# Coalesced stores of the split Q/K parts, and initialisation of the ones rows and columns spread over two engines

A Trainium2 kernel in raw Bass, reviewed for correctness before it was run.

## The reference

~~~python
import numpy as np
import jax
import jax.numpy as jnp
def _softmax(x, axis=-1):
    return jax.nn.softmax(x, axis=axis)
def _gelu(x):
    return jax.nn.gelu(x, approximate=True)
def _silu(x):
    return jax.nn.silu(x)
def _sigmoid(x):
    return jax.nn.sigmoid(x)
def _layernorm(x, axis=-1, eps=1e-05):
    m = jnp.mean(x, axis=axis, keepdims=True)
    v = jnp.var(x, axis=axis, keepdims=True)
    return (x - m) / jnp.sqrt(v + eps)
def _scatter_add(tgt, idx, src, axis=0):
    return tgt.at[idx].add(src)
def _segment_sum(src, seg, n):
    return jax.ops.segment_sum(src, seg, n)
kernel_name = 'mk_seq_postln_d1_jaxref_r8_438e2a'
def setup_inputs(seed: int=0):
    np.random.seed(seed)
    _w = jnp.asarray
    def _L0_attn_setup():
        import jax, jax.numpy as jnp
        import numpy as np
        import math
        B, T, DIM, NH = (2, 256, 256, 16)
        HD = DIM // NH
        def rotate_half(x):
            h = x.shape[-1] // 2
            return jnp.concatenate([-x[..., h:], x[..., :h]], axis=-1)
        def rope_tables(t_len, rot_dim, base=10000.0, dtype=jnp.float32):
            inv_freq = 1.0 / base ** (jnp.arange(0, rot_dim, 2, dtype=dtype) / rot_dim)
            t = jnp.arange(t_len, dtype=dtype)
            ang = jnp.einsum('i,j->ij', t, inv_freq)
            return (jnp.sin(ang), jnp.cos(ang))
        def apply_rope(q, k, sin, cos):
            h = q.shape[-1] // 2
            q1, q2 = (q[..., :h], q[..., h:])
            k1, k2 = (k[..., :h], k[..., h:])
            sin = sin[None, None]
            cos = cos[None, None]
            q1r = q1 * cos + rotate_half(q1) * sin
            k1r = k1 * cos + rotate_half(k1) * sin
            return (jnp.concatenate([q1r, q2], axis=-1), jnp.concatenate([k1r, k2], axis=-1))
        key = jax.random.key(seed)
        ks = jax.random.split(key, 5)
        s = 1.0 / math.sqrt(DIM)
        return {'x': jax.random.normal(ks[0], (B, T, DIM), jnp.float32), 'wq': jax.random.normal(ks[1], (DIM, DIM), jnp.float32) * s, 'wk': jax.random.normal(ks[2], (DIM, DIM), jnp.float32) * s, 'wv': jax.random.normal(ks[3], (DIM, DIM), jnp.float32) * s, 'wo': jax.random.normal(ks[4], (DIM, DIM), jnp.float32) * s}
    _L0_attn_in = _L0_attn_setup()
    def _L0_ffn_setup():
        import jax, jax.numpy as jnp
        import numpy as np
        HIDDEN = 256
        INTER = 1024
        B, S = (4, 128)
        def _qmatmul(x, w_int8, scale):
            y = jnp.einsum('bsh,ho->bso', x, w_int8.astype(x.dtype))
            return y * scale
        key = jax.random.key(seed)
        ks = jax.random.split(key, 7)
        x = jax.random.normal(ks[0], (B, S, HIDDEN), dtype=jnp.float32)
        w_gate = jax.random.randint(ks[1], (HIDDEN, INTER), -128, 128, dtype=jnp.int32).astype(jnp.int8)
        w_up = jax.random.randint(ks[2], (HIDDEN, INTER), -128, 128, dtype=jnp.int32).astype(jnp.int8)
        w_down = jax.random.randint(ks[3], (INTER, HIDDEN), -128, 128, dtype=jnp.int32).astype(jnp.int8)
        s_gate = jax.random.uniform(ks[4], (INTER,), dtype=jnp.float32) * 0.02 + 0.001
        s_up = jax.random.uniform(ks[5], (INTER,), dtype=jnp.float32) * 0.02 + 0.001
        s_down = jax.random.uniform(ks[6], (HIDDEN,), dtype=jnp.float32) * 0.02 + 0.001
        return {'x': x, 'w_gate': w_gate, 'w_up': w_up, 'w_down': w_down, 's_gate': s_gate, 's_up': s_up, 's_down': s_down}
    _L0_ffn_in = _L0_ffn_setup()
    _d = {'L0_attn_x': _L0_attn_in['x'], 'L0_attn_wq': _L0_attn_in['wq'], 'L0_attn_wk': _L0_attn_in['wk'], 'L0_attn_wv': _L0_attn_in['wv'], 'L0_attn_wo': _L0_attn_in['wo'], 'L0_ffn_w_gate': _L0_ffn_in['w_gate'], 'L0_ffn_w_up': _L0_ffn_in['w_up'], 'L0_ffn_w_down': _L0_ffn_in['w_down'], 'L0_ffn_s_gate': _L0_ffn_in['s_gate'], 'L0_ffn_s_up': _L0_ffn_in['s_up'], 'L0_ffn_s_down': _L0_ffn_in['s_down']}
    _x0 = _d['L0_attn_x']
    _d['L0_attn_x'] = jax.random.normal(jax.random.fold_in(jax.random.key(seed), 1), (4, 1024, 256), dtype=_x0.dtype)
    del _x0
    return _d
def reference(L0_attn_x, L0_attn_wq, L0_attn_wk, L0_attn_wv, L0_attn_wo, L0_ffn_w_gate, L0_ffn_w_up, L0_ffn_w_down, L0_ffn_s_gate, L0_ffn_s_up, L0_ffn_s_down):
    def _L0_attn_ref(x, wq, wk, wv, wo):
        import jax, jax.numpy as jnp
        import numpy as np
        import math
        B, T, DIM, NH = (2, 256, 256, 16)
        HD = DIM // NH
        def rotate_half(x):
            h = x.shape[-1] // 2
            return jnp.concatenate([-x[..., h:], x[..., :h]], axis=-1)
        def rope_tables(t_len, rot_dim, base=10000.0, dtype=jnp.float32):
            inv_freq = 1.0 / base ** (jnp.arange(0, rot_dim, 2, dtype=dtype) / rot_dim)
            t = jnp.arange(t_len, dtype=dtype)
            ang = jnp.einsum('i,j->ij', t, inv_freq)
            return (jnp.sin(ang), jnp.cos(ang))
        def apply_rope(q, k, sin, cos):
            h = q.shape[-1] // 2
            q1, q2 = (q[..., :h], q[..., h:])
            k1, k2 = (k[..., :h], k[..., h:])
            sin = sin[None, None]
            cos = cos[None, None]
            q1r = q1 * cos + rotate_half(q1) * sin
            k1r = k1 * cos + rotate_half(k1) * sin
            return (jnp.concatenate([q1r, q2], axis=-1), jnp.concatenate([k1r, k2], axis=-1))
        b, t, c = x.shape
        def proj(w):
            return (x @ w.T).reshape(b, t, NH, HD).transpose(0, 2, 1, 3)
        q, k, v = (proj(wq), proj(wk), proj(wv))
        sin, cos = rope_tables(t, HD, dtype=x.dtype)
        q, k = apply_rope(q, k, sin, cos)
        att = jnp.einsum('bhqd,bhkd->bhqk', q, k) * (1.0 / math.sqrt(HD))
        att = jax.nn.softmax(att, axis=-1)
        y = jnp.einsum('bhqk,bhkd->bhqd', att, v)
        y = y.transpose(0, 2, 1, 3).reshape(b, t, c)
        return y @ wo.T
    def _L0_ffn_ref(x, w_gate, w_up, w_down, s_gate, s_up, s_down):
        import jax, jax.numpy as jnp
        import numpy as np
        HIDDEN = 256
        INTER = 1024
        B, S = (4, 128)
        def _qmatmul(x, w_int8, scale):
            y = jnp.einsum('bsh,ho->bso', x, w_int8.astype(x.dtype))
            return y * scale
        gate = jax.nn.silu(_qmatmul(x, w_gate, s_gate))
        up = _qmatmul(x, w_up, s_up)
        fuse = gate * up
        return _qmatmul(fuse, w_down, s_down)
    x = L0_attn_x
    x = _layernorm(x + _L0_attn_ref(x, L0_attn_wq, L0_attn_wk, L0_attn_wv, L0_attn_wo), axis=-1)
    x = _layernorm(x + _L0_ffn_ref(x, L0_ffn_w_gate, L0_ffn_w_up, L0_ffn_w_down, L0_ffn_s_gate, L0_ffn_s_up, L0_ffn_s_down), axis=-1)
    return x
_drawn_inputs = setup_inputs
def setup_inputs(seed=0):
    import zlib
    import numpy as np
    out = dict(_drawn_inputs(seed))
    spreads = {}
    factors = {}
    for name, (base, spread) in spreads.items():
        noise = np.random.default_rng([zlib.crc32(name.encode()), seed]).standard_normal(out[name].shape)
        drawn = base * np.exp(spread * noise) if base else spread * noise
        out[name] = jnp.asarray(drawn.astype(out[name].dtype))
    for name, factor in factors.items():
        out[name] = (out[name] * factor).astype(out[name].dtype)
    return out
~~~

## The kernel before

This version passed the check below.

Parts that the change does not touch are left out, as marked.

~~~python
import concourse.bass as bass
from concourse import mybir
from contextlib import ExitStack
def build_attention_ffn_block(nc, x_nat, x_cols, w_qkv, w_out, rope_cos, rope_sin,
                              w_gate, w_up, w_down, s_gate, s_up, s_down, out):
    fp32, fp32r, bf16, i8 = mybir.dt.float32, mybir.dt.float32r, mybir.dt.bfloat16, mybir.dt.int8
    ALU, ACT, AX = mybir.AluOpType, mybir.ActivationFunctionType, mybir.AxisListType
    ds = bass.ds
    P = 128
    TOKENS, C = x_nat.shape
    BATCH = 4
    T = TOKENS // BATCH
    NH, HD = 16, 16
    HALF = HD // 2
    INTER = 4 * w_gate.shape[1]
    KC = C // P
    NB = 512
    CH = NB
    CHUNKS = TOKENS // CH
    TPC = CH // P
    G = 4
    GROUPS = BATCH * NH // G
    GPB = NH // G
    KT = T // P
    QC = T // CH
    PARTS = 3
    TERMS_Q, TERMS_K = (0, 0, 1, 0, 2, 1), (0, 1, 0, 2, 0, 1)
    NT = len(TERMS_Q)
    STACK = NT * HD
    SHIFT = STACK + PARTS
    SCALE = float(HD) ** -0.5
    OT = INTER // P
    EPS = 1e-5
    STEPS = 4 * KT
    BODIES = GROUPS // 2
    LEAD = 24
    MPC = G * TPC
    MPG = QC * MPC
    EPC = KT * G
    FIRST_T = MPC + 2
    q_parts = nc.dram_tensor("q_parts", [BATCH * C, PARTS, T], bf16).ap()
    k_parts = nc.dram_tensor("k_parts", [BATCH * C, PARTS, T], bf16).ap()
    y_raw = nc.dram_tensor("y_raw", [BATCH * C, T], fp32).ap()
    row_sums = nc.dram_tensor("row_sums", [BATCH * NH, T], fp32).ap()
    row_rinv = nc.dram_tensor("row_rinv", [BATCH * NH, T], fp32).ap()
    ctx = ExitStack()
    with ctx:
        def sb_in(stack, name, shape, dt):
            return stack.enter_context(nc.sbuf_tensor(name, shape, dt))
        def sb(name, shape, dt):
            return sb_in(ctx, name, shape, dt)
        def sem(name):
            return ctx.enter_context(nc.semaphore(name))
# ... lines 54 to 64 left out
        with ExitStack() as late:
            f_hi = [sb_in(late, f"f_hi{s}", [P, OT, CH], fp32r) for s in range(2)]
            f_lo = [sb_in(late, f"f_lo{s}", [P, OT, CH], fp32r) for s in range(2)]
        q_stack = [sb(f"q_stack{p}", [SHIFT, QC, G, CH], bf16) for p in range(2)]
        k_stack = [sb(f"k_stack{p}", [SHIFT, G, T], bf16) for p in range(2)]
        v_ones = [sb(f"v_ones{p}", [P, KT, G, 2 * HD], fp32) for p in range(2)]
        with ExitStack() as raw:
            w_raw = sb_in(raw, "w_raw", [P, KC, 8 * P], fp32)
# ... lines 73 to 76 left out
        mx_parts = sb("mx_parts", [P, P], bf16)
        mx_rows = sb("mx_rows", [PARTS * MPC, P], bf16)
        o_sb = sb("o_sb", [P, 2, CH], fp32)
        w8_sb = sb("w8_sb", [P, 3, KC * INTER // 4], mybir.dt.int32)
        with ExitStack() as p1:
# ... lines 82 to 90 left out
            rest = sb_in(p1, "rest", [P, 4, CH], fp32)
            parts = sb_in(p1, "parts", [P, 4, PARTS, CH], bf16)
        sums_sb = sb("sums_sb", [P, BATCH, NH * T // P], fp32)
        y_in = sb("y_in", [P, KC, CH], fp32)
# ... lines 95 to 111 left out
        ps = ctx.enter_context(nc.psum_tensor("ps", [P, 8 * NB], fp32))
# ... lines 113 to 118 left out
        first_mx_t = bank[4 + 2 * ((FIRST_T + 1) % 2)].bitcast(bf16)
        mx_part = [mx_parts[:, k * MPC:(k + 1) * MPC] for k in range(PARTS)]
        ad_ps = ps[:, 0:2 * NB]
        b_ps = ps[:, 2 * NB:4 * NB]
# ... lines 123 to 137 left out
        v_copied = proj_read[6:]
        parts_stored = [sem(f"parts_stored{a}") for a in range(4)]
        consts_done, ident0 = sem("consts_done"), sem("ident0")
        k_loaded = [sem(f"k_loaded{p}") for p in range(2)]
        q_loaded = [[sem(f"q_loaded{p}_{qc}") for qc in range(QC)] for p in range(2)]
        ones_done = sem("ones_done")
        v_ready = sem("v_ready")
        mscore_full = sem("mscore_full")
        mscore_free = [sem(f"mscore_free{k}") for k in range(2)]
# ... lines 147 to 150 left out
        pv_done, pv_free = sem("pv_done"), sem("pv_free")
        o_stored = [sem(f"o_stored{p}") for p in range(2)]
        sums_loaded = [sem(f"sums_loaded{k}") for k in range(2)]
        rinv_stored = [sem(f"rinv_stored{k}") for k in range(2)]
        rinv_done = sem("rinv_done")
        y_loaded, y_normed = sem("y_loaded"), sem("y_normed")
        a_done, attn_read = sem("a_done"), sem("attn_read")
        ln_step = [sem(f"ln_step{k}") for k in range(2)]
        var_ready = [sem(f"var_ready{k}") for k in range(2)]
        rstd_ready = [sem(f"rstd_ready{k}") for k in range(2)]
        x1_ready = sem("x1_ready")
        b_done, x1t_hi_done, x1t_ready = sem("b_done"), sem("x1t_hi_done"), sem("x1t_ready")
        ffn_cast = sem("ffn_cast")
        g_full, u_full = sem("g_full"), sem("u_full")
        silu_done = [sem(f"silu_done{k}") for k in range(2)]
        fused_done = [sem(f"fused_done{k}") for k in range(2)]
        f_hi_done = sem("f_hi_done")
        f_lo_done = [sem(f"f_lo_done{k}") for k in range(2)]
        d_done, down_read = sem("d_done"), sem("down_read")
        out_ready, out_stored = sem("out_ready"), sem("out_stored")
        START = 1
        from_start = [*proj_read[:2], *proj_read[3:5], *v_copied, *rest_done, *lo_done, *rope_added, *parts_stored,
                      score_full, pv_done, pv_free, *o_stored, *silu_done,
                      *fused_done, d_done, down_read, *f_lo_done, out_stored]
        PARTS_STORE = 16 * PARTS
        STACK_LOAD = 16 * NT
        SHIFT_LOAD = 16
        O_STORE = 16 * (G + 1)
        Y_LOAD = 16 * (KC + KC + 1)
        w_piece = [slice(0, 3 * P), slice(3 * P, 6 * P), slice(6 * P, 8 * P)]
        block = ctx.enter_context(nc.Block())
        @block.sync
        def _(sp):
            def load_x(n, s):
                sp.dma_start(x_raw[:, s, :, :],
                             x_cols.rearrange("(k p) t -> p k t", p=P)[:, :, ds(n * CH, CH)])\
                  .then_inc(x_loaded[s], 16)
            def load_w(n):
                sp.dma_start(w_raw[:, :, w_piece[n]], w_qkv.rearrange("(k p) n -> p k n", p=P)[:, :, w_piece[n]])\
                  .then_inc(w_loaded[n], 16)
            load_x(0, 0)
            load_w(0)
            sp.dma_start(cos_sb[:, :], rope_cos).then_inc(tables_loaded, 16)
            sp.dma_start(sin_sb[:, :], rope_sin).then_inc(tables_loaded, 16)
            load_w(1)
            load_w(2)
            load_x(1, 1)
            for n, w in enumerate((w_gate, w_up)):
                sp.dma_start(w8_sb[:, n, :].rearrange("p (k o) -> p k o", k=KC),
# ... lines 200 to 206 left out
            def load_k(g, p, terms=range(NT)):
                k_rows = k_parts[ds(g * G * HD, G * HD), :, :].rearrange("(h d) part t -> d part h t", d=HD)
                for n in terms:
                    sp.dma_start(k_stack[p][n * HD:(n + 1) * HD, :, :], k_rows[:, TERMS_K[n], :, :])\
                      .then_inc(k_loaded[p], 16)
            def load_q(g, p, qc, terms=range(NT)):
                q_rows = q_parts[ds(g * G * HD, G * HD), :, qc * CH:(qc + 1) * CH]\
                    .rearrange("(h d) part t -> d part h t", d=HD)
                for n in terms:
                    sp.dma_start(q_stack[p][n * HD:(n + 1) * HD, qc, :, :], q_rows[:, TERMS_Q[n], :, :])\
                      .then_inc(q_loaded[p][qc], 16)
            def load_shift(c, rc):
                p, qc = (rc // QC) % 2, rc % QC
                sp.wait_ge(mx_copied, c + 1)
                sp.dma_start(q_stack[p][STACK:SHIFT, qc, :, :].rearrange("a h q -> a (h q)"), mx_rows[:, :])\
                  .then_inc(shift_loaded, 16)
            def phase1(i, last, load_first=False):
                for s in range(2):
                    n = 2 * i + s
                    if not last:
                        sp.wait_ge(x_loaded[0], 16)
                        sp.wait_ge(x_lo_done, n + 1)
                        load_x(n + 2, s)
                    for a in (1, 0, 3, 2):
                        if load_first and a != 2:
                            third = (1, 0, 3).index(a)
                            terms = range(NT // 3 * third, NT // 3 * (third + 1))
                            if s == 0:
                                load_k(0, 0, terms)
                            load_q(0, 0, s, terms)
                        if last and s == 1 and a == 0:
                            load_shift(0, 0)
                        dst = (q_parts if a < 2 else k_parts)
                        rows = dst[ds(i * C, C), :, s * CH:(s + 1) * CH]\
                            .rearrange("(h j d) part t -> j h d part t", j=2, d=HALF)[a % 2]
                        sp.wait_ge(x_loaded[0], 16)
                        sp.wait_ge(lo_done[a], START + n + 1)
                        for part in range(PARTS):
                            sp.dma_start(rows[:, :, part, :], parts[:, a, part, :])\
                              .then_inc(parts_stored[a], 16)
            with sp.Fori(0, BATCH - 2) as i:
                phase1(i, False)
            for a in range(4):
                sp.wait_ge(parts_stored[a], START + PARTS_STORE * QC)
            phase1(BATCH - 2, False, True)
            phase1(BATCH - 1, True)
            def store_o(i, k):
                c, p, qc = 4 * i + k, k % 2, k % QC
                g = 2 * i + k // QC
                sp.wait_ge(x_loaded[0], 16)
                sp.wait_ge(pv_free, START + c + 1)
                for h in range(G):
                    sp.dma_start(y_raw[ds(g * G * HD + h * HD, HD), qc * CH:(qc + 1) * CH],
                                 o_sb[2 * HD * h:2 * HD * h + HD, p, :]).then_inc(o_stored[p], 16)
                sp.dma_start(row_sums[ds(g * G, G), qc * CH:(qc + 1) * CH],
                             o_sb[HD:P:2 * HD, p, :]).then_inc(o_stored[p], 16)
            load_q(1, 1, 0)
            for a in range(4):
                sp.wait_ge(parts_stored[a], START + PARTS_STORE * CHUNKS)
            def invert_sums(batch, count):
                for b in range(batch, batch + count):
                    sp.dma_start(sums_sb[:, b, :], row_sums[b * NH:(b + 1) * NH, :]
                                 .rearrange("r (a t) -> (r a) t", a=P // NH)).then_inc(sums_loaded[b // 3], 16)
                sp.wait_ge(rinv_done, batch + count)
# ... lines 271 to 285 left out
            def phase2(i, last):
                sp.wait_ge(x_loaded[0], 16)
                sp.wait_ge(score_full, START + 2 * QC * EPC * i)
                load_k(2 * i + 1, 1)
                load_q(2 * i + 1, 1, 1)
                load_shift(4 * i + 1, 1)
                if not last:
                    sp.wait_ge(x_loaded[0], 16)
                    sp.wait_ge(score_full, START + 2 * QC * EPC * i + EPC)
                    load_q(2 * i + 2, 0, 0)
                store_o(i, 0)
                load_shift(4 * i + 2, 2)
                if not last:
                    sp.wait_ge(x_loaded[0], 16)
                    sp.wait_ge(score_full, START + 2 * QC * EPC * i + QC * EPC)
                    load_k(2 * i + 2, 0)
                    load_q(2 * i + 2, 0, 1)
# ... lines 303 to 309 left out
                if not last:
                    sp.wait_ge(x_loaded[0], 16)
                    sp.wait_ge(score_full, START + 2 * QC * EPC * i + (QC + 1) * EPC)
                    load_q(2 * i + 3, 1, 0)
                    load_shift(4 * i + 4, 4)
# ... lines 315 to 344 left out
        def _(pe):
            def max_scores(i, r, half):
# ... lines 347 to 350 left out
                ins = nc.tensor.matmul(mscore[r % 2][:, half * NB:(half + 1) * NB],
                                       q_stack[p][0:STACK, qc, h, qt * P:(qt + 1) * P],
                                       k_stack[p][0:STACK, h, half * NB:(half + 1) * NB],
                                       start=True, stop=True)
                if half == 1:
# ... lines 356 to 404 left out
                        if first is not None:
                            first_maxima(first + 6 + v)
            with pe.Fori(0, BATCH - 2) as i:
                phase1(i)
            pe.wait_ge(consts_done, 2)
            phase1(BATCH - 2, (None, 0))
            phase1(BATCH - 1, (LEAD // 3, 2 * LEAD // 3))
            def scores(t, rt, h):
                p, qc, kt = (rt // (QC * KT)) % 2, (rt // KT) % QC, rt % KT
                pe.wait_ge(exp_done[h % 2], 2 * t + h // 2)
                nc.tensor.matmul(score[h % 2], k_stack[p][0:SHIFT, h, kt * P:(kt + 1) * P],
                                 q_stack[p][0:SHIFT, qc, h, :],
                                 start=True, stop=True).then_inc(score_full, 1)
            def times_v(t, rt):
                p, kt = (rt // (QC * KT)) % 2, rt % KT
                for k in range(2):
                    pe.wait_ge(exp_done[k], 2 * (t + 1))
                for h in range(G):
                    ins = nc.tensor.matmul(pv[2 * HD * h:2 * HD * (h + 1), :], v_ones[p][:, kt, h, :],
                                           probs[:, rt % 2, h, :], start=(kt == 0), stop=(kt == KT - 1),
                                           skip_group_check=True)
                ins.then_inc(pv_done, 1)
            for b in range(8):
                pe.wait_ge(proj_read[b], START + CHUNKS)
            pe.wait_ge(ones_done, 4)
            pe.wait_ge(shift_loaded, SHIFT_LOAD)
            for h in range(G):
                scores(0, 0, h)
            def phase2(i, last):
                for j in range(STEPS):
                    t = STEPS * i + j
                    if (j + 1) % KT == 0 and not (last and j == STEPS - 1):
                        pe.wait_ge(shift_loaded, SHIFT_LOAD * (4 * i + (j + 1) // KT + 1))
                    r = 2 * j + LEAD
                    ahead = not (last and r >= 2 * MPG)
                    behind = not (last and j == STEPS - 1)
                    if ahead and r % MPC == 0:
                        p, qc = (r // MPG) % 2, (r // MPC) % QC
                        if qc == 0:
                            pe.wait_ge(k_loaded[p], STACK_LOAD * (i + 1 + (r // MPG) // 2))
                        pe.wait_ge(q_loaded[p][qc], STACK_LOAD * (i + 1 + (r // MPG) // 2))
                    for h, halves in enumerate((((0, 0),), ((0, 1), (1, 0)), ((1, 1),), ())):
                        if behind:
                            scores(t + 1, j + 1, h)
                        if ahead:
                            for u, half in halves:
                                max_scores(i, r + u, half)
                    if j % KT == 0:
                        pe.wait_ge(pv_free, START + 4 * i + j // KT)
                    if j % (QC * KT) == 0:
                        pe.wait_ge(v_ready, 2 * i + j // (QC * KT) + 1)
                    times_v(t, j)
                    if j % KT == 4 and not (last and j == STEPS - 4):
                        transpose_max(4 * i + j // KT + 1, mx_t)
            with pe.Fori(0, BODIES - 1) as i:
                phase2(i, False)
            phase2(BODIES - 1, True)
            for k in range(2):
                pe.wait_ge(exp_done[k], GROUPS * QC * EPC // 2)
                pe.wait_ge(mscore_free[k], GROUPS * MPG // 2)
            pe.wait_ge(pv_free, START + GROUPS * QC)
            pe.wait_ge(mx_copied, GROUPS * QC)
            pe.wait_ge(ffn_cast, 3)
            def attn_out(m):
# ... lines 469 to 528 left out
        def _(act):
# ... lines 530 to 538 left out
            def phase1(i, last):
                for s in range(2):
                    n = 2 * i + s
                    def high_plain(side):
                        a, b = 2 * side + 1, 3 * side + 2
                        act.wait_ge(proj_done, 8 * n + b + 1)
                        act.wait_ge(parts_stored[a], START + PARTS_STORE * n)
                        nc.scalar.activation(parts[:, a, 0, :], p1_bank[b], ACT.Copy).then_inc(hi_done[a], 1)
                    def high_rotated(side):
                        a = 2 * side
                        act.wait_ge(rope_added[side], START + n + 1)
                        act.wait_ge(parts_stored[a], START + PARTS_STORE * n)
                        nc.scalar.activation(parts[:, a, 0, :], roped[:, side, :], ACT.Copy)\
                          .then_inc(hi_done[a], 1)
                    def copy_v(v):
# ... lines 554 to 559 left out
                    def middle(a):
                        act.wait_ge(rest_done[a], START + n + 1)
                        nc.scalar.activation(parts[:, a, 1, :], rest[:, a, :], ACT.Copy).then_inc(mid_done[a], 1)
                    high_plain(0)
                    high_rotated(0)
# ... lines 565 to 584 left out
            def phase2(i, last):
                for j in range(STEPS):
                    t = STEPS * i + j
                    if not (last and j == STEPS - 1):
                        act.wait_ge(pv_done, START + t)
                        exps(t + 1, j + 1)
                    if j % KT == KT - 1:
                        k = j // KT
                        act.wait_ge(pv_done, START + t + 1)
                        act.wait_ge(o_stored[k % 2], START + O_STORE * (2 * i + k // 2))
# ... lines 595 to 619 left out
            act.wait_ge(ffn_loaded, 16 * 7)
            x1t_high(0, 0)
            first_half(0, 0)
            def phase3(n, s, left):
                silu_gate(n, 4)
                silu_gate(n, 5)
                fused_high(n, s, 4)
                silu_gate(n, 6)
                fused_high(n, s, 5)
                if left > 0:
                    x1t_high(n + 1, 1 - s)
                fused_high(n, s, 6)
                silu_gate(n, 7)
                fused_high(n, s, 7)
                if left > 0:
                    act.wait_ge(d_done, START + n)
                    first_half(n + 1, 1 - s)
            with act.Fori(0, CHUNKS // 2 - 1) as i:
                for s in range(2):
                    phase3(2 * i + s, s, 2)
            for s in range(2):
                phase3(CHUNKS - 2 + s, s, 1 - s)
        @block.vector
        def _(dve):
            for p in range(2):
                nc.vector.memset(k_stack[p][STACK:SHIFT, :, :], 1.0).then_inc(ones_done, 1)
                nc.vector.memset(v_ones[p][:, :, :, :], 1.0).then_inc(ones_done, 1)
            for n in range(3):
                dve.wait_ge(w_hi_done, n + 1)
                nc.vector.tensor_tensor(w_lo[:, :, w_piece[n]], w_raw[:, :, w_piece[n]],
                                        w_hi[:, :, w_piece[n]].bitcast(fp32), ALU.subtract).then_inc(w_lo_done, 1)
            dve.wait_ge(tables_loaded, 32)
            def row_max(i, r):
                dve.wait_ge(mscore_full, 2 * MPG * i + r + 1)
                nc.vector.tensor_reduce(out=mx[:, (r // MPC) % 2, r % MPC:r % MPC + 1], in_=mscore[r % 2],
                                        axis=AX.X, op=ALU.max).then_inc(mscore_free[r % 2], 1)
            def split_max(c, rc):
                m = mx[:, rc % 2, :]
                for k in range(2):
                    dve.wait_ge(mscore_free[k], MPC // 2 * (c + 1))
                nc.vector.tensor_scalar(mx_part[0], m, -1.0, None, ALU.mult).then_inc(mx_step, 1)
                dve.wait_ge(mx_step, 3 * c + 1)
                nc.vector.scalar_tensor_tensor(out=mx_rest[:, :], in0=m, scalar=-1.0, in1=mx_part[0],
                                               op0=ALU.mult, op1=ALU.subtract).then_inc(mx_step, 1)
                dve.wait_ge(mx_step, 3 * c + 2)
                nc.vector.tensor_copy(mx_part[1], mx_rest[:, :]).then_inc(mx_step, 1)
                dve.wait_ge(mx_step, 3 * c + 3)
                nc.vector.tensor_tensor(mx_part[2], mx_rest[:, :], mx_part[1], ALU.subtract)\
                  .then_inc(mx_split, 1)
            def copy_rows(c, src):
                dve.wait_ge(mx_transposed, c + 1)
                dve.wait_ge(shift_loaded, SHIFT_LOAD * c)
                nc.vector.tensor_copy(mx_rows[:, :], src[0:PARTS * MPC, 0:P]).then_inc(mx_copied, 1)
            def phase1(i, maxima=(None, None)):
                for s in range(2):
                    n = 2 * i + s
                    cols = slice(s * CH, (s + 1) * CH)
                    def rope(side):
                        b = 3 * side
                        dve.wait_ge(proj_done, 8 * n + b + 2)
                        dve.wait_ge(rope_added[side], START + n)
                        nc.vector.tensor_tensor(rope_a[:, side, :], p1_bank[b], cos_sb[:, cols], ALU.mult)\
                          .then_inc(proj_read[b], 1)
                        nc.vector.tensor_tensor(rope_r[:, side, :], p1_bank[b + 1], sin_sb[:, cols], ALU.mult)\
                          .then_inc(proj_read[b + 1], 1)
                    def take_rest(a):
                        dve.wait_ge(hi_done[a], n + 1)
                        dve.wait_ge(lo_done[a], START + n)
                        src = p1_bank[3 * (a // 2) + 2] if a % 2 else roped[:, a // 2, :]
                        nc.vector.tensor_tensor(rest[:, a, :], src, parts[:, a, 0, :], ALU.subtract)\
                          .then_inc(rest_done[a], 1)
                    def maximum(k):
# ... lines 692 to 712 left out
            with dve.Fori(0, BATCH - 2) as i:
                phase1(i)
            nc.vector.memset(mx_parts[:, PARTS * MPC:P], 0.0)
            phase1(BATCH - 2, (None, 0))
            phase1(BATCH - 1, (LEAD // 3, 2 * LEAD // 3))
            def invert(b):
                dve.wait_ge(sums_loaded[b // 3], 16 * (3 if b < 3 else 1))
                nc.vector.reciprocal(sums_sb[:, b, :], sums_sb[:, b, :]).then_inc(rinv_done, 1)
            def phase2(i, last):
                for j in range(STEPS):
                    for r in (2 * j + LEAD, 2 * j + LEAD + 1):
                        if not (last and r >= 2 * MPG):
                            row_max(i, r)
                    if not (last and j // KT == STEPS // KT - 1):
                        if j % KT == 3:
                            split_max(4 * i + j // KT + 1, j // KT + 1)
                        if j % KT == 4:
                            copy_rows(4 * i + j // KT + 1, mx_t)
                    if last and j in (20, 22, 24):
                        invert(j // 2 - 10)
# ... lines 733 to 735 left out
            def moments(m, k, step, steps, src):
# ... lines 737 to 739 left out
                for t in range(TPC):
                    ins = nc.vector.bn_stats(st[:, k, t, :], src[:, t, :])
                stepped(ins, 1)
                mean_e, dev_e, mean_o, dev_o = (st[:, k, :, c] for c in (1, 2, 4, 5))
                nc.vector.tensor_tensor(ln_mean[:, k, :], mean_e, mean_o, ALU.add)
                nc.vector.tensor_tensor(ln_diff[:, k, :], mean_e, mean_o, ALU.subtract)
                stepped(nc.vector.tensor_tensor(ln_dev[:, k, :], dev_e, dev_o, ALU.add), 2)
                nc.vector.tensor_scalar(ln_mean[:, k, :], ln_mean[:, k, :], 0.5, None, ALU.mult)
                nc.vector.tensor_scalar(ln_dev[:, k, :], ln_dev[:, k, :], 1.0 / C, EPS, ALU.mult, ALU.add)
                stepped(nc.vector.scalar_tensor_tensor(out=ln_diff[:, k, :], in0=ln_diff[:, k, :], scalar=0.25,
                                                       in1=ln_diff[:, k, :], op0=ALU.mult, op1=ALU.mult), 3)
                nc.vector.tensor_tensor(var_eps[:, k, :], ln_dev[:, k, :], ln_diff[:, k, :], ALU.add)\
                  .then_inc(var_ready[k], 1)
            def normalise(m, k, src, dst, done):
                dve.wait_ge(rstd_ready[k], m + 1)
                for t in range(TPC):
                    ins = nc.vector.tensor_scalar(dst[:, t, :], src[:, t, :], ln_mean[:, k, t:t + 1],
                                                  rstd[:, k, t:t + 1], ALU.subtract, ALU.mult)
                    if k == 1 or t == TPC - 1:
                        ins.then_inc(done, 1)
            def moments1(m):
                dve.wait_ge(a_done, m + 1)
                dve.wait_ge(y_loaded, Y_LOAD * (m + 1))
                nc.vector.tensor_tensor(res1[:, :, :], ad_ps.rearrange("p (t c) -> p t c", c=C), x_in[:, :, :],
                                        ALU.add).then_inc(attn_read, 1)
                dve.wait_ge(attn_read, m + 1)
                moments(m, 0, 0, 3, res1)
            def moments2(m, s):
                dve.wait_ge(d_done, START + m + 1)
                nc.vector.tensor_tensor(res2[:, :, :], ad_ps.rearrange("p (t c) -> p t c", c=C),
                                        sd_sb[:, :].unsqueeze(1).to_broadcast([P, TPC, C]), ALU.mult)\
                  .then_inc(down_read, 1)
                dve.wait_ge(down_read, START + m + 1)
                nc.vector.tensor_tensor(res2[:, :, :], res2[:, :, :], x1[s][:, :, :], ALU.add)\
                  .then_inc(ln_step[1], 1)
                dve.wait_ge(ln_step[1], 4 * m + 1)
                moments(m, 1, 1, 4, res2)
            def fuse(n, o):
                dve.wait_ge(u_full, OT * n + o + 1)
                dve.wait_ge(silu_done[o % 2], START + OT // 2 * n + o // 2 + 1)
                dve.wait_ge(f_lo_done[o % 2], START + OT // 2 * n + o // 2)
                nc.vector.scalar_tensor_tensor(out=fused[:, o % 2, :], in0=u_ps[o % 2], scalar=su_sb[:, o:o + 1],
                                               in1=silu[:, o % 2, :], op0=ALU.mult, op1=ALU.mult)\
                  .then_inc(fused_done[o % 2], 1)
            def x1t_low(m, s):
                dve.wait_ge(x1t_hi_done, m + 1)
                nc.vector.tensor_tensor(x1t_lo[s][:, :, :], b_ps.rearrange("p (k t) -> p k t", k=KC),
                                        x1t_hi[s][:, :, :].bitcast(fp32), ALU.subtract).then_inc(x1t_ready, 1)
            dve.wait_ge(ffn_loaded, 16 * 7)
# ... lines 789 to 818 left out
            for s in range(2):
                phase3(CHUNKS - 2 + s, s, 1 - s)
        @block.gpsimd
        def _(pool):
            for count in from_start:
                pool.sem_inc(count, START)
            nc.gpsimd.memset(ident_f[:, :], 0.0).then_inc(ident0, 1)
            nc.gpsimd.memset(ident_b[:, :], 0.0).then_inc(ident0, 1)
            nc.gpsimd.memset(neg_half[:, :], -0.5).then_inc(ident0, 1)
            pool.wait_ge(ident0, 3)
            nc.gpsimd.affine_select(out=ident_f[:, :], in_=ident_f[:, :], compare_op=ALU.not_equal, fill=1.0,
                                    base=0, pattern=[[-1, P]], channel_multiplier=1).then_inc(consts_done, 1)
            nc.gpsimd.affine_select(out=ident_b[:, :], in_=ident_b[:, :], compare_op=ALU.not_equal, fill=1.0,
                                    base=0, pattern=[[-1, P]], channel_multiplier=1).then_inc(consts_done, 1)
            def x_low(n, s):
                pool.wait_ge(x_hi_done, n + 1)
                nc.gpsimd.tensor_tensor(x_lo[s][:, :, :], x_raw[:, s, :, :], x_hi[s][:, :, :].bitcast(fp32),
                                        ALU.subtract).then_inc(x_lo_done, 1)
            x_low(0, 0)
            x_low(1, 1)
            def phase1(i, last):
                for s in range(2):
                    n = 2 * i + s
                    def add_rope(side):
                        pool.wait_ge(proj_read[3 * side], START + n + 1)
                        pool.wait_ge(proj_read[3 * side + 1], START + n + 1)
                        pool.wait_ge(rest_done[2 * side], START + n)
                        nc.gpsimd.tensor_tensor(roped[:, side, :], rope_a[:, side, :], rope_r[:, side, :],
                                                ALU.add).then_inc(rope_added[side], 1)
                    def low(a):
                        pool.wait_ge(mid_done[a], n + 1)
                        nc.gpsimd.tensor_tensor(parts[:, a, 2, :], rest[:, a, :], parts[:, a, 1, :],
                                                ALU.subtract).then_inc(lo_done[a], 1)
                    add_rope(0)
                    low(1)
                    low(0)
                    add_rope(1)
                    low(3)
                    low(2)
                    if not last:
                        x_low(n + 2, s)
            with pool.Fori(0, BATCH - 1) as i:
                phase1(i, False)
            phase1(BATCH - 1, True)
            pool.wait_ge(lo_done[2], START + CHUNKS)
            def place_v(g, b, hg, p):
                nc.gpsimd.tensor_copy(
                    v_ones[p][:, :, :, 0:HD],
                    v_all[:, ds(b, 1), ds(hg, 1), :, :].rearrange("p a b k (h d) -> p (a b k) h d", d=HD))\
                  .then_inc(v_ready, 1)
            for v in range(2):
                pool.wait_ge(v_copied[v], START + QC)
            place_v(0, 0, 0, 0)
            pool.wait_ge(ffn_loaded, 16 * 7)
            for w, n, k in ((wg_sb, 0, KC), (wu_sb, 1, KC), (wd_sb, 2, OT)):
                nc.gpsimd.tensor_copy(w[:, :, :], w8_sb[:, n, :].bitcast(i8).rearrange("p (k o) -> p k o", k=k))\
                  .then_inc(ffn_cast, 1)
            def phase2(i, last):
                g = 2 * i + 1
                pool.wait_ge(ones_done, 4)
                pool.wait_ge(pv_done, START + STEPS * i)
                place_v(g, g // GPB, g % GPB, 1)
                if not last:
                    g = 2 * i + 2
                    pool.wait_ge(ones_done, 4)
                    pool.wait_ge(pv_done, START + STEPS * i + STEPS // 2)
                    place_v(g, g // GPB, g % GPB, 0)
            with pool.Fori(0, BODIES - 1) as i:
                phase2(i, False)
            phase2(BODIES - 1, True)
            pool.wait_ge(ident0, 3)
            def norm_y(m):
                pool.wait_ge(y_loaded, Y_LOAD * (m + 1))
                pool.wait_ge(a_done, m)
                nc.gpsimd.tensor_tensor(y_n[:, :, :], y_in[:, :, :], r_in[:, :, :], ALU.mult).then_inc(y_normed, 1)
            def root(m, k):
                pool.wait_ge(var_ready[k], m + 1)
                nc.gpsimd.tensor_tensor(rstd[:, k, :], var_eps[:, k, :], neg_half[:, :], ALU.pow)\
                  .then_inc(rstd_ready[k], 1)
            def fused_low(n, s, tiles):
                for o in tiles:
                    pool.wait_ge(f_hi_done, OT * n + o + 1)
                    nc.gpsimd.tensor_tensor(f_lo[s][:, o, :], fused[:, o % 2, :],
                                            f_hi[s][:, o, :].bitcast(fp32), ALU.subtract)\
                      .then_inc(f_lo_done[o % 2], 1)
# ... lines 904 to 907 left out
            def phase3(n, s, left):
# ... lines 909 to 916 left out
                if left > 0:
                    fused_low(n + 1, 1 - s, (2, 3))
            with pool.Fori(0, CHUNKS // 2 - 1) as i:
                for s in range(2):
                    phase3(2 * i + s, s, 2)
            for s in range(2):
                phase3(CHUNKS - 2 + s, s, 1 - s)
def kernel(**inputs):
# ... lines 925 to 928 left out
    HEADS, HD, HALF, T = 16, 16, 8, 1024
    x = np.asarray(inputs["L0_attn_x"])
    B, _, C = x.shape
    x_nat = np.ascontiguousarray(x.reshape(B * T, C))
    heads = np.arange(HEADS)[:, None] * HD
    d = np.arange(HALF)[None, :]
    rotary = (heads + d).ravel()
    partner = (heads + (d + HALF // 2) % HALF).ravel()
    plain = (heads + HALF + d).ravel()
    wq, wk, wv, wo = (np.asarray(inputs[f"L0_attn_{n}"]) for n in ("wq", "wk", "wv", "wo"))
    w_qkv = np.ascontiguousarray(np.concatenate(
# ... lines 940 to 942 left out
    angle = inv_freq[:, None] * np.arange(T, dtype=np.float32)[None, :]
    sign = np.where(np.arange(HALF) < HALF // 2, -1.0, 1.0).astype(np.float32)[:, None]
    cos = np.tile(np.cos(angle), (HEADS, 1)).astype(np.float32)
    sin = np.tile(sign * np.sin(angle), (HEADS, 1)).astype(np.float32)
# ... lines 947 to 961 left out
    args = [nc.dram_tensor(n, a.shape, mybir.dt.from_np(a.dtype), kind="ExternalInput").ap()
            for n, a in arrays.items()]
    out = nc.dram_tensor("out", (B * T, C), mybir.dt.float32, kind="ExternalOutput").ap()
# ... lines 965 to 968 left out
~~~

## The change

The three per-part stores of each Q or K piece become one DMA of 128 partitions by three parts. The row order in `q_parts` and `k_parts` becomes a plain interleave of the rotary and plain halves, which is free because scores contract over the head dimension. The memsets of the ones rows in `k_stack[1]` and the ones columns in `v_ones` leave the start of the Vector queue. Buffer 0 is set early and just after the first weight split, and buffer 1 is set by GpSimd shortly before the attention phase needs it.

~~~diff
--- before.py
+++ after.py
@@ -171,9 +171,9 @@
         START = 1
         from_start = [*proj_read[:2], *proj_read[3:5], *v_copied, *rest_done, *lo_done, *rope_added, *parts_stored,
                       score_full, pv_done, pv_free, *o_stored, *silu_done,
                       *fused_done, d_done, down_read, *f_lo_done, out_stored]
-        PARTS_STORE = 16 * PARTS
+        PARTS_STORE = 16
         STACK_LOAD = 16 * NT
         SHIFT_LOAD = 16
         O_STORE = 16 * (G + 1)
         Y_LOAD = 16 * (KC + KC + 1)
@@ -237,14 +237,12 @@
                         if last and s == 1 and a == 0:
                             load_shift(0, 0)
                         dst = (q_parts if a < 2 else k_parts)
                         rows = dst[ds(i * C, C), :, s * CH:(s + 1) * CH]\
-                            .rearrange("(h j d) part t -> j h d part t", j=2, d=HALF)[a % 2]
+                            .rearrange("(m j) part t -> j m part t", j=2)[a % 2]
                         sp.wait_ge(x_loaded[0], 16)
                         sp.wait_ge(lo_done[a], START + n + 1)
-                        for part in range(PARTS):
-                            sp.dma_start(rows[:, :, part, :], parts[:, a, part, :])\
-                              .then_inc(parts_stored[a], 16)
+                        sp.dma_start(rows, parts[:, a, :, :]).then_inc(parts_stored[a], 16)
             with sp.Fori(0, BATCH - 2) as i:
                 phase1(i, False)
             for a in range(4):
                 sp.wait_ge(parts_stored[a], START + PARTS_STORE * QC)
@@ -425,15 +423,17 @@
                                            skip_group_check=True)
                 ins.then_inc(pv_done, 1)
             for b in range(8):
                 pe.wait_ge(proj_read[b], START + CHUNKS)
-            pe.wait_ge(ones_done, 4)
+            pe.wait_ge(ones_done, 2)
             pe.wait_ge(shift_loaded, SHIFT_LOAD)
             for h in range(G):
                 scores(0, 0, h)
             def phase2(i, last):
                 for j in range(STEPS):
                     t = STEPS * i + j
+                    if (j + 1) == QC * KT:
+                        pe.wait_ge(ones_done, 4)
                     if (j + 1) % KT == 0 and not (last and j == STEPS - 1):
                         pe.wait_ge(shift_loaded, SHIFT_LOAD * (4 * i + (j + 1) // KT + 1))
                     r = 2 * j + LEAD
                     ahead = not (last and r >= 2 * MPG)
@@ -640,15 +640,15 @@
             for s in range(2):
                 phase3(CHUNKS - 2 + s, s, 1 - s)
         @block.vector
         def _(dve):
-            for p in range(2):
-                nc.vector.memset(k_stack[p][STACK:SHIFT, :, :], 1.0).then_inc(ones_done, 1)
-                nc.vector.memset(v_ones[p][:, :, :, :], 1.0).then_inc(ones_done, 1)
+            nc.vector.memset(k_stack[0][STACK:SHIFT, :, :], 1.0).then_inc(ones_done, 1)
             for n in range(3):
                 dve.wait_ge(w_hi_done, n + 1)
                 nc.vector.tensor_tensor(w_lo[:, :, w_piece[n]], w_raw[:, :, w_piece[n]],
                                         w_hi[:, :, w_piece[n]].bitcast(fp32), ALU.subtract).then_inc(w_lo_done, 1)
+                if n == 0:
+                    nc.vector.memset(v_ones[0][:, :, :, :], 1.0).then_inc(ones_done, 1)
             dve.wait_ge(tables_loaded, 32)
             def row_max(i, r):
                 dve.wait_ge(mscore_full, 2 * MPG * i + r + 1)
                 nc.vector.tensor_reduce(out=mx[:, (r // MPC) % 2, r % MPC:r % MPC + 1], in_=mscore[r % 2],
@@ -867,9 +867,15 @@
                     v_all[:, ds(b, 1), ds(hg, 1), :, :].rearrange("p a b k (h d) -> p (a b k) h d", d=HD))\
                   .then_inc(v_ready, 1)
             for v in range(2):
                 pool.wait_ge(v_copied[v], START + QC)
+            pool.wait_ge(ones_done, 2)
             place_v(0, 0, 0, 0)
+            pool.wait_ge(v_ready, 1)
+            nc.gpsimd.memset(v_ones[1][:, :, :, :], 1.0).then_inc(ones_done, 1)
+            pool.wait_ge(ones_done, 3)
+            nc.gpsimd.memset(k_stack[1][STACK:SHIFT, :, :], 1.0).then_inc(ones_done, 1)
+            pool.wait_ge(ones_done, 4)
             pool.wait_ge(ffn_loaded, 16 * 7)
             for w, n, k in ((wg_sb, 0, KC), (wu_sb, 1, KC), (wd_sb, 2, OT)):
                 nc.gpsimd.tensor_copy(w[:, :, :], w8_sb[:, n, :].bitcast(i8).rearrange("p (k o) -> p k o", k=k))\
                   .then_inc(ffn_cast, 1)
~~~

## The check

The check is the build for the chip, then a run in the instruction-level simulator with its race detector on. The run must end, and the outputs must be finite and agree with the reference within bounds. The ways it can end:

A. it passes
B. a data race: two accesses to the same memory (SBUF, PSUM or DRAM) that nothing orders, a PSUM bank conflict among them
C. a semaphore race: a wait that different increments can meet, or an increment or clear that is not ordered with a wait and can change what the wait sees
D. deadlock or hang: instructions wait on each other for ever, whether the build finds the cycle, the simulator stops, or the run times out
E. NaN or inf turns up in an output or on the way
F. wrong values: finite, but they differ from the reference by more than the check allows
G. a read of memory that was never written or still holds another tile's data, or an access out of bounds
H. the build refuses the kernel: no space, an operand or instruction that the hardware rules do not allow, or a check of the builder such as low-precision accumulation
I. the chip stops the program with an error

## The review, before the run

**Row layout of `q_parts` and `k_parts`.** Partition m holds head m//8, element m%8, because `rotary` and `plain` are head-major with `HALF` = 8.
- The old row was 16h + 8j + d. The new view `"(m j) part t -> j m part t"` gives row 2m + j = 16h + 2d + j.
- Head h therefore still owns rows 16h..16h+15, and j = 0, 1 together fill every row, so no row is left unwritten.
- Only the order inside the head changes. `a % 2` and the view are the same for Q (a = 0, 1) and K (a = 2, 3).
- `load_q` and `load_k` both take d as rows of `"(h d) part t -> d part h t"`, so both stacks get the same permutation and the dot product keeps its terms.
- Rotary is finished in `roped` before the store. V does not pass through these tensors.

**Store shape.** `rows` is [128, 3, 512] with row step 2·3·1024, and `parts[:, a, :, :]` is [128, 3, 512]. The last dim is contiguous on both sides. The descriptor count is a few hundred, far from any limit.

**`parts_stored` counts.** There is now one DMA per (n, a), so 16 per chunk, and `PARTS_STORE = 16` matches.
- ACT waits `START + PARTS_STORE * n` before overwriting part 0 in `high_plain` and `high_rotated`.
- Parts 1 and 2 follow through `hi_done`, `rest_done` and `mid_done`.
- Store n+1 waits for `lo_done[a]`, which lies behind that ACT wait, so at most one store per semaphore is in flight. No partial count from a later DMA can satisfy an earlier wait.
- SP's wait of START + 32 before the group 0 loads means chunks 0 and 1 are stored, which is batch 0. START + 128 means all eight chunks.

**`ones_done` counts.** DVE adds 1 (`k_stack[0]`) and 2 (`v_ones[0]`). Pool waits for 2 before `place_v(0, 0, 0, 0)`, adds 3 (`v_ones[1]`), waits for 3, adds 4 (`k_stack[1]`) and waits for 4. The third increment cannot precede the second, so PE's wait for 2 can only be met by DVE's pair.

**Readers of buffer 0.** `scores(0, 0, h)` reads `k_stack[0][0:SHIFT]` after the wait for 2. `times_v` reads `v_ones[0]` after `v_ready` 1, and Pool's placement comes after its own wait for 2.

**Readers of buffer 1.**
- `scores` takes p = 1 first at rt = 16, called with j = 15. The new wait for 4 stands at `(j + 1) == QC * KT`, which is 16, ahead of that call.
- `max_scores` reaches p = 1 earlier, at r = 32 (j = 4), but reads only `[0:STACK]`, rows 0..95. The memset covers rows 96..98.
- `load_k(1, 1)` may run beside that memset. It also writes only rows 0..95, so the bytes are disjoint.
- `v_ones[1]` is set before `place_v` for group 1, which waits for 4. PE reads it at j = 16 after `v_ready` 2.

**Aliasing.** `k_stack` and `v_ones` share space with the late `f_hi` and `f_lo`. Pool's memset of `k_stack[1]` is ordered before ACT's `f_hi` writes through PE's wait for 4 and `score_full`. `f_lo` is written by Pool itself, after waits. `w_raw` is allocated while the stacks are live, so the moved memsets do not touch it.

**Deadlock.** DVE's second memset needs only `w_hi_done`. Pool's new waits need only DVE's early work and its own increments. Nothing between them waits for phase 2 of PE.

**Hardware rules.** The memset starts at partition 96, as the DVE form did. Both targets are SBUF, which GpSimd may write.

**Numerics.** Only the order of accumulation inside a score changes.

**Least trust:** the `ones_done` hand-over for buffer 1, since PE's early wait for 4 now stands at j = 15 and the increments to 3 and 4 come from Pool. The trace above closes it.

Chances: A 0.88, B 0.04, C 0.02, D 0.01, E 0.01, F 0.02, G 0.01, H 0.01, I 0.00.

Forecast: A

## The result

The version passed the check.

## Which parts matter

Each of these was run through the same check:

- the change without its part at lines 241 to 246 (from `.rearrange("(h j d) part t -> j h d part t", j=2, d=HALF)[a % 2]`) of the kernel before: failed with a semaphore race ("SemaphoreRace: Activation (I-3618) waits for semaphore $141 parts_stored1 >= 17, which can be met by SP (I-94) (incremented it to 17) and also by SP (I-104) (incremented it to 49): on hardware the wait may pass after either.")
- the change without its part at lines 644 to 646 (from `for p in range(2):`) of the kernel before: failed with a data race ("RaceCondition: Single-core race (core 0) / WRITE(v_ones0) without proper synchronization with prior op WRITE(v_ones0) which is DVE instruction #2, but this WRITE is only synchronized with DVE instructions through #0. / Prior Instruction I-4913 : DVE Memset out=[dt.float32@v_ones0_set:[[1024, 128], [1, 1024]]] mode=Const constant=1065353216  update:S[ones_done]++1")
- the change without its part at lines 651 to 872 (from `dve.wait_ge(tables_loaded, 32)`) of the kernel before: deadlocked ("DeadlockException: Deadlock detected! / simulate(): machine quiescent with 10 timeline(s) still parked — deadlock: /   core 0 I-1205: parked on SemWait { wait: SyncWait { sync_type: semaphore, id: 152, ant_name: Some("ones_done"), wait_mode: sem_ge_imm, wait_value: Some(2), wait_reg: None }, receive_overhead_ns: 12 }")

## Why

**The result.** The version passed. Two semaphores carry the risk, and the left-out runs bear on both.

**`parts_stored`: count and store must change together.** With one DMA per (n, a) each chunk adds 16, so `PARTS_STORE = 16` names a completed chunk.
- ACT waits `START + PARTS_STORE * n` before it rewrites `parts[:, a, 0, :]`. SP issues the next store of that a only after `lo_done[a]`, which lies behind that ACT wait. So one store per semaphore is in flight.
- The run that kept the three stores under the new constant failed on exactly this. The wait for 17 on `parts_stored1` is 1 + 16·1, so n = 1 and a = 1.
- Three stores take the count through 17, 33 and 49. The tool found that the wait could be met by the increment to 17 and also by the one to 49. ACT's rewrite of part 0, and the rewrites of parts 1 and 2 that follow it, could then meet stores that still read them.
- SP's own waits scale the same way: START + 32 for one batch and START + 128 for all eight chunks.

**Row order.** Partition m is head m//8, element m%8, so row 2m + j equals 16h + 2d + j.
- Each head keeps its sixteen rows, and j = 0 and 1 fill them all.
- Q and K share the view and the `a % 2` choice, so both are permuted alike and the score sum keeps its terms.
- `"(j m)"` in place of `"(m j)"`, or the new view on one of the two tensors only, would give wrong scores. Neither was run: the run with the old view had it on both tensors and stopped at the semaphore race.

**`ones_done`: one increment per value, in a fixed order.** DVE gives 1 and 2, and Pool gives 3 and 4 after `pool.wait_ge(ones_done, 2)` and `pool.wait_ge(ones_done, 3)`.
- PE's wait for 2 therefore means `k_stack[0]` and `v_ones[0]`.
- Without the part from line 651 to 872, both the new DVE memset and the Pool lines are gone. The semaphore stops at 1, from `k_stack[0]`.
- In code order the DVE memset after the first weight split would have given 2. PE's `pe.wait_ge(ones_done, 2)`, after phase 1, is the only wait for 2 left. It waits for an increment that no instruction makes, not for another waiter, and this agrees with the parked wait value of 2.

**The old loop had to go.** With `for p in range(2):` kept beside the new memset, `v_ones[0]` is written twice on DVE, with only the wait for `w_hi_done` to reach 1 between. The tool reported two unordered writes of `v_ones0`. The text names the earlier one as a DVE memset. That the later one is the `if n == 0:` memset is read from the code.

**Buffer 1.**
- PE first reads rows 96 to 98 of `k_stack[1]` in `scores` called at j = 15 of the first trip. The wait for 4 under `(j + 1) == QC * KT` stands ahead of that call.
- The `v_ready` wait at j = 16 comes after it, so it could not have covered that read. Dropping the new wait, or testing `j` instead of `j + 1`, would leave the read unordered as far as the printed code shows (not run).
- `max_scores` and `load_k(1, 1)` may come earlier, but both touch only rows 0 to 95.
- Pool's `place_v` for group 1 follows its own wait for 4.

**Not settled.** No run removes the PE waits alone, or `pool.wait_ge(v_ready, 1)`. No run shows whether `pool.wait_ge(ones_done, 2)` is needed for `v_ones[0]`, which earlier code placed without it.

## On a chip

The pass says nothing about time. The Trainium skill's SBUF page says that GpSimd shares an SBUF port pair with VectorE under an exclusive lock, so whether moving the buffer 1 memsets to GpSimd gains anything on a chip is open. The gain from merging the stores is open too. Nothing shown measures either.

## The review in hindsight

The forecast of A was right. Two steps decided it. The first was the count for `parts_stored`, "at most one store per semaphore is in flight". The run with the three stores kept shows what that step protects: there the wait for 17 became ambiguous.

The second was placing PE's wait for 4 ahead of `scores` at j = 15, while separating rows 0..95 from 96..98 for the earlier readers and loads of `k_stack[1]`. No run tests that wait alone, so the support for it is the code and the pass.

One step was thin. "`f_lo` is written by Pool itself, after waits" names no wait. The line that closes it for Pool's two memsets is `pool.wait_ge(ones_done, 4)`, right after them and long before `fused_low`.

## What to carry to other kernels

When several DMAs on one semaphore are merged into one, change the store and the constant in its waits together, and check whether increments of different DMAs in flight can meet the same wait; the mixed version was a semaphore race. When an initialisation moves between engines, list each increment in order against every wait value. Remove the old write too: a write left behind was reported as a data race, and a missing increment parked the wait for good.
